# A change to a kernel

A Trainium2 kernel in Tile for eight cores. Each change is traced through the code before it is run; then its result is given, and at the end why.

## The inputs

From the reference program:

~~~python
kernel_name = 'mk_decoder_preln_d1_seqx_r4_0f9587'
~~~

The reference program's inputs, by name, type and shape, before any split over the cores:

~~~text
x: bfloat16 [4, 512, 512]
ctx_512: bfloat16 [4, 512, 128]
L0_attn_wq_w: bfloat16 [512, 512]
L0_attn_wq_b: bfloat16 [512]
L0_attn_wk_w: bfloat16 [512, 128]
L0_attn_wk_b: bfloat16 [128]
L0_attn_wv_w: bfloat16 [512, 128]
L0_attn_wv_b: bfloat16 [128]
L0_attn_o_w: bfloat16 [512, 512]
L0_attn_o_b: bfloat16 [512]
L0_xattn_W: bfloat16 [1, 256]
L0_xattn_b: bfloat16 [1]
L0_ffn_gate_w: bfloat16 [8, 512]
L0_ffn_w1: bfloat16 [8, 512, 704]
L0_ffn_w2: bfloat16 [8, 352, 512]
L0_ffn_sw1: bfloat16 [352, 512]
L0_ffn_sw2: bfloat16 [352, 512]
L0_ffn_sw3: bfloat16 [512, 352]
~~~

## The kernel

This version passes the check below. Parts that the changes do not touch are left out, as marked.

~~~python
import numpy as np
from concourse import bass, mybir
from concourse.libnrt import PhysicalAddress, get_dma_mask_from_physical, logical_to_physical_core_id
BF = mybir.dt.bfloat16
F32 = mybir.dt.float32
AF = mybir.ActivationFunctionType
OP = mybir.AluOpType
ET = mybir.EngineType
NP_BF = mybir.dt.np(BF)
D = 512
T = 512
I = 352
E = 8
CH = ((0, 128), (128, 128), (256, 96))
EPS = 1e-5
def input_shard_spec():
    return {
        "x": (("core_a", "core_b"), None, None),
        "ctx_512": (("core_a", "core_b"), None, None),
    }
def _tables():
    half = 16
    inv = 1.0 / 10000.0 ** (np.arange(half, dtype=np.float32) / half)
    ang = np.arange(T, dtype=np.float32)[:, None] * inv[None, :]
    cos = np.tile(np.cos(ang), (1, 2)).astype(np.float32)
    sin = np.tile(np.sin(ang), (1, 2)).astype(np.float32)
# ... lines 27 to 29 left out
    ident = np.eye(128, dtype=np.float32)
    per_half = []
    for h in range(2):
# ... lines 33 to 35 left out
        per_half.append(np.concatenate([ident, kt, qt, mask], axis=1))
    return np.stack(per_half).astype(NP_BF)
DBGL = []
LASTK = {}
class Clock:
    def __init__(self):
        self.free = {"pe": 1.9, "act": 1.6, "dve": 1.3, "pool": 0.6, "dma": 0.0, "sp": 0.3}
        self.w = {}
        self.r = {}
        self.rd = {}
        self.psum = set()
        self.prev = {}
        self.tags = {}
        self.cols = {}
    def key(self, ap):
        return ap.tensor.name
    def alloc(self, pool_name, bufs, tag, ap):
        lst = self.tags.setdefault((pool_name, tag), [])
        k = self.key(ap)
        if pool_name.startswith("ps"):
            self.psum.add(k)
        if len(lst) >= bufs:
            self.prev[k] = lst[-bufs]
        lst.append(k)
    def slot_free(self, pool_name, bufs, tag):
        lst = self.tags.get((pool_name, tag), [])
        return self.touched(lst[-bufs]) + 0.15 if len(lst) >= bufs else 0.0
    def touched(self, k):
        return max(self.w.get(k, (0.0, ""))[0], self.r.get(k, 0.0))
    def avail(self, ap, eng="pe"):
        t, e = self.w.get(self.key(ap), (0.0, eng))
        if e == eng:
            return t + (0.12 if eng == "dve" else 0.0)
        return t + 0.19
    def op(self, eng, dur, reads, writes, cols=0.0):
        st = self.free[eng]
        for ap in reads:
            st = max(st, self.avail(ap, eng))
            k = self.key(ap)
            if k in self.psum and self.rd.get(k, eng) != eng:
# ... lines 76 to 87 left out
        self.st = st
        self.free[eng] = end
# ... lines 90 to 95 left out
        return end
def _n(ap):
    n = 1
    for d in ap.shape[1:]:
        n *= d
    return n
class Eng:
    def __init__(self, clock, name, real):
        self._c, self._name, self._real = clock, name, real
    def __getattr__(self, fn):
        real = getattr(self._real, fn)
        c, eng = self._c, self._name
        def call(*args, **kw):
            aps = {}
            if args:
# ... lines 111 to 148 left out
class Pool_:
    def __init__(self, clock, name, bufs, real):
        self.c, self.name, self.bufs, self.real = clock, name, bufs, real
    def tile(self, shape, dt, name, tag=None):
        kw = {} if tag is None else {"tag": tag}
        ap = self.real.tile(shape, dt, name=name, **kw)
        self.c.alloc(self.name, self.bufs, tag or name, ap)
        return ap
class Order:
    def __init__(self, clock, filler):
        self.c = clock
        self.streams = []
        self.filler = filler
    def add(self, gen):
        s = [gen, []]
        self.streams.append(s)
        self.step(s)
        return s
    def step(self, s):
        try:
            s[1] = next(s[0]) or []
        except StopIteration:
            self.streams.remove(s)
    def ready(self, s):
        t = 0.0
        for x in s[1]:
            if callable(x):
                t = max(t, x())
            elif isinstance(x, tuple):
                t = max(t, x[0].c.slot_free(x[0].name, x[0].bufs, x[1]))
            else:
                t = max(t, self.c.avail(x))
        return t
    def run(self, until=None):
        while self.streams:
            if until is not None and until():
                return
            now = self.c.free["pe"]
            r = [(self.ready(s), s) for s in self.streams]
            pick = next((s for t, s in r if t <= now + 0.15), None)
            if pick is None:
                t, pick = min(r, key=lambda v: v[0])
                if self.filler is not None and t - now > 0.3:
                    self.filler(t - 0.15)
                self.c.free["pe"] = max(self.c.free["pe"], t)
            self.step(pick)
def kernel(tc, ins, outs):
    nc = tc.nc
    with tc.manual_schedule(engines={ET.PE, ET.Activation, ET.DVE, ET.Pool}):
        _body(tc, nc, ins, outs[0])
def _body(tc, nc, ins, out):
# ... lines 200 to 203 left out
    ck = Clock()
    pe, act, dve, gp = (Eng(ck, n, r) for n, r in (("pe", nc.tensor), ("act", nc.scalar), ("dve", nc.vector), ("pool", nc.gpsimd)))
# ... lines 206 to 213 left out
    ):
        wk, wa = Pool_(ck, "wk", 2, wk_), Pool_(ck, "wa", 8, wa_)
        psS, psM, psG = Pool_(ck, "psS", 2, psS_), Pool_(ck, "psM", 2, psM_), Pool_(ck, "psG", 2, psG_)
        psY = Pool_(ck, "psY", 1, psY_)
        Y0_, Y1_ = (psY, "yp0"), (psY, "yp1")
        S_, M_, G_ = (psS, "S"), (psM, "misc"), (psG, "gu")
        def bank(name, slot=M_, dt=F32, shape=None):
            return slot[0].tile(shape or [128, 512], dt, name=name, tag=slot[1])
        def row(ap):
            return ap.rearrange("(o f) -> o f", o=1)
        def ld(q, out, in_, slow=1.0):
# ... lines 225 to 236 left out
        xs = [sb.tile([128, D], BF, name=f"xs{j}") for j in range(4)]
        ld("sp", xs[0][:], x[0, 0:128, :])
        ld("act", xs[1][:], x[0, 128:256, :])
        htab = sb.tile([128, 128 + 256 + 128 + 64], BF, name="htab")
        ld("sp", htab[:], half_d[bass.ds(half_sp, 1), :, :].rearrange("o p f -> (o p) f"))
        ident = htab[:, 0:128]
        ktab = htab[:, 128:384].rearrange("p (j s d) -> p j s d", j=4, s=2)
        qtab = htab[:, 384:512].rearrange("p (t s d) -> p t s d", t=2, s=2)
        mask = htab[:, 512:576]
        wkv = sb.tile([128, 4, 256], BF, name="wkv")
        ld("act", wkv[:, :, 0:128], ins["L0_attn_wk_w"].rearrange("(k p) f -> p k f", p=128), 2.0)
        ld("sp", wkv[:, :, 128:256], ins["L0_attn_wv_w"].rearrange("(k p) f -> p k f", p=128), 2.0)
        brow = sb.tile([1, 768], BF, name="brow")
        orow = sb.tile([1, 512], BF, name="orow")
        wx = sb.tile([128, 2], BF, name="wx")
        xb = sb.tile([128, 1], BF, name="xb")
# ... lines 253 to 258 left out
        wq_s = sb.tile([128, 4, D], BF, name="wq_s")
# ... lines 260 to 262 left out
        ctxs = sb.tile([128, 4, 128], BF, name="ctxs")
        ld("sp", ctxs[:], ctx[0].rearrange("(j p) d -> p j d", p=128), 2.0)
        xo = sb.tile([128, 2, D], BF, name="xo")
# ... lines 266 to 269 left out
        gate = sb.tile([8, D], BF, name="gate")
        ld("sp", gate[:], ins["L0_ffn_gate_w"][:, :])
        wo_s = sb.tile([128, 4, D], BF, name="wo_s")
        ld("sp", wo_s[:], ins["L0_attn_o_w"].rearrange("(k p) f -> p k f", p=128))
        sw_raw = [sb.tile([128, 3, D], BF, name=f"sw_raw{w}") for w in range(2)]
        for w, nm in enumerate(("L0_ffn_sw1", "L0_ffn_sw2")):
            ld("sp", sw_raw[w][:, 0:2, :], ins[nm][0:256, :].rearrange("(k p) f -> p k f", p=128))
            ld("sp", sw_raw[w][0:96, 2, :], ins[nm][256:352, :])
        sw3_raw = sb.tile([128, 4, I], BF, name="sw3_raw")
# ... lines 279 to 281 left out
        for e in range(E):
            w1.append(sb.tile([128, 4, 2 * I], BF, name=f"w1_{e}"))
            w2.append(sb.tile([128, 3, D], BF, name=f"w2_{e}"))
# ... lines 285 to 287 left out
        warm = sb.tile([128, 512], BF, name="warm")
        nc.vector.memset(warm[:], 0.25)
        ones = sb.tile([1, 128], BF, name="ones")
        nc.vector.memset(ones[:], 1.0)
        mhalf = sb.tile([128, 2], F32, name="mhalf")
        nc.vector.memset(mhalf[:], -0.5)
        vaug = [sb.tile([128, 2, 4, 33], BF, name=f"vaug{t}") for t in range(2)]
        actw = sb.tile([128, 1], F32, name="actw")
        nc.scalar.activation(out=actw[:], in_=mhalf[:, 0:1], func=AF.Exp)
        P = [[sb.tile([128, 2 * t + 2, 4, 128], BF, name=f"P{t}{b}") for b in range(2)] for t in range(2)]
        every = [sb.tile([128, 8, D], BF, name=f"every{t}") for t in range(2)]
        sink = psY.tile([128, D], F32, name="sink", tag="yp1")
        for t in range(2):
            nc.vector.memset(vaug[t][:], 1.0)
        for t in range(2):
            for b in range(2):
                nc.vector.memset(P[t][b][:, 2 * t + 1, :, 0:64], 0.0)
        ck.free["dve"] = 3.1
        ck.free["act"] = 3.1
        def dummies(until):
            while ck.free["pe"] < until and ck.cols.get(int((ck.free["pe"] + 8.6) / 3.4133), 0) < 3200:
                pe.matmul(sink[:, 0:256], warm[:, 0:128], warm[:, 0:256], start=True, stop=True)
        def later(d):
            at = ck.free["pe"] + d
            return lambda: at
        def rstd_of(var_ap, dst, n):
            ve = wk.tile([128, n], F32, name="ve")
            dve.tensor_scalar(out=ve[:], in0=var_ap, scalar1=EPS, scalar2=None, op0=OP.add)
            gp.tensor_tensor(out=dst, in0=ve[:], in1=mhalf[:, 0:n], op=OP.pow)
        xnT = [sb.tile([128, 4, 128], BF, name=f"xnT{j}") for j in range(4)]
        xown = [sb.tile([128, 4, 128], BF, name=f"xown{t}") for t in range(2)]
        kT = [sb.tile([128, 2, 128], BF, name=f"kT{t}") for t in range(2)]
        qT = [sb.tile([128, 4, 128], BF, name=f"qT{t}") for t in range(2)]
        def stage_qkv(t):
            Q_ = (M_, G_)[t]
            st = sb.tile([128, 2, 6], F32, name=f"st{t}")
            mv = sb.tile([128, 2, 2], F32, name=f"mv{t}")
            xns = []
            rs = []
            for jj in range(2):
                yield [xs[2 * t + jj]]
                dve.bn_stats(out=st[:, jj, :], in_=xs[2 * t + jj][:])
                dve.bn_aggr(out=mv[:, jj, :], in_=st[:, jj, :])
                rs.append(wk.tile([128, 1], F32, name=f"rs{jj}"))
                rstd_of(mv[:, jj, 1:2], rs[jj][:], 1)
            for jj in range(2):
                yield [rs[jj]]
                xn = wk.tile([128, D], BF, name="xn")
                dve.tensor_scalar(out=xn[:], in0=xs[2 * t + jj][:], scalar1=mv[:, jj, 0:1], scalar2=rs[jj][:],
                                  op0=OP.subtract, op1=OP.mult)
                xns.append(xn)
            for jj in range(2):
                yield [xns[jj], htab, Q_]
                tp = bank("tp", Q_, BF, [128, 4, 128])
                for k in range(4):
                    pe.transpose(tp[:, k, :], xns[jj][:, k * 128:(k + 1) * 128], ident)
                act.copy(out=xnT[2 * t + jj][:], in_=tp[:])
                dve.tensor_copy(out=xown[t][:, :, jj * 64:(jj + 1) * 64],
                                in_=xnT[2 * t + jj][:].rearrange("p k (h r) -> p k h r", h=2)[:, :, bass.ds(half_dv, 1), :].rearrange("p k h r -> p k (h r)"))
            yield [xnT[2 * t], wkv, brow, Q_]
            kvp = bank("kvp", Q_)
            for jj in range(2):
                yield [xnT[2 * t + jj]]
                for k in range(4):
                    pe.matmul(kvp[:, jj * 256:(jj + 1) * 256], xnT[2 * t + jj][:, k, :], wkv[:, k, :], start=(k == 0), stop=False)
                pe.matmul(kvp[:, jj * 256:(jj + 1) * 256], ones[:], brow[:, 512:768], start=False, stop=True)
            kv4 = kvp[:].rearrange("p (j s f) -> p j s f", j=2, s=2)
            kc = wk.tile([128, 2, 4, 32], BF, name="kc")
            ks = wk.tile([128, 2, 4, 32], BF, name="ks")
            kr = wk.tile([128, 2, 4, 32], BF, name="kr")
            kin = kv4[:, :, 0, :].rearrange("p j (g d) -> p j g d", g=4)
            kt_ = ktab[:, 2 * t:2 * t + 2]
            dve.tensor_tensor(out=kc[:], in0=kin, in1=kt_[:, :, 0:1, :].broadcast_to([128, 2, 4, 32]), op=OP.mult)
            for s_ in range(2):
                dve.tensor_tensor(out=ks[:, :, :, s_ * 16:(s_ + 1) * 16], in0=kin[:, :, :, (1 - s_) * 16:(2 - s_) * 16],
                                  in1=kt_[:, :, 1:2, s_ * 16:(s_ + 1) * 16].broadcast_to([128, 2, 4, 16]), op=OP.mult)
            act.copy(out=vaug[t][:, :, :, 0:32], in_=kv4[:, :, 1, :].rearrange("p j (g d) -> p j g d", g=4))
            dve.tensor_tensor(out=kr[:], in0=kc[:], in1=ks[:], op=OP.add)
            yield [xown[t], wq_s, Q_]
            qp = bank("qp", Q_)
            for k in range(4):
                if k == 2:
                    yield []
                pe.matmul(qp[:], xown[t][:, k, :], wq_s[:, k, :], start=(k == 0), stop=False)
            pe.matmul(qp[:], ones[:], brow[:, 0:512], start=False, stop=True)
            qc = wk.tile([128, 16, 32], BF, name="qc")
            qs = wk.tile([128, 16, 32], BF, name="qs")
            qr = wk.tile([128, 4, 4, 32], BF, name="qr")
            src = qp[:].rearrange("p (h d) -> p h d", h=16)
            dve.tensor_tensor(out=qc[:], in0=src, in1=qtab[:, t, 0:1, :].broadcast_to([128, 16, 32]), op=OP.mult)
            for s_ in range(2):
                dve.tensor_tensor(out=qs[:, :, s_ * 16:(s_ + 1) * 16], in0=src[:, :, (1 - s_) * 16:(2 - s_) * 16],
                                  in1=qtab[:, t, 1:2, s_ * 16:(s_ + 1) * 16].broadcast_to([128, 16, 16]), op=OP.mult)
            dve.tensor_tensor(out=qr[:].rearrange("p c g d -> p g c d"), in0=qc[:].rearrange("p (g c) d -> p g c d", g=4),
                              in1=qs[:].rearrange("p (g c) d -> p g c d", g=4), op=OP.add)
            yield [kr, Q_]
            tk = bank("tk", Q_, BF, [128, 6, 128])
            for jj in range(2):
                pe.transpose(tk[:, jj, :], kr[:, jj].rearrange("p g d -> p (g d)"), ident)
            act.copy(out=kT[t][:], in_=tk[:, 0:2, :])
            yield [qr]
            for c in range(4):
                pe.transpose(tk[:, 2 + c, :], qr[:, c].rearrange("p g d -> p (g d)"), ident)
            dve.tensor_copy(out=qT[t][:], in_=tk[:, 2:6, :])
        scale = 1.0 / float(np.sqrt(np.float32(32)))
        attn = [sb.tile([128, D], BF, name=f"attn{t}") for t in range(2)]
        def stage_attn(t):
            nkb = 2 * t + 2
            mb = mask[:, None, :].broadcast_to([128, 4, 64])
            def pv_of(g):
                Pg = P[t][g % 2]
                pv = bank("pv")
                for c in range(4):
                    for kb in range(nkb):
                        pe.matmul(pv[:, c * 33:(c + 1) * 33], Pg[:, kb, c, :], vaug[kb // 2][:, kb % 2, g, :],
                                  start=(kb == 0), stop=(kb == nkb - 1))
                pv3 = pv[:, 0:132].rearrange("p (c d) -> p c d", c=4)
                rc = wk.tile([128, 4, 1], F32, name="rc")
                dve.reciprocal(out=rc[:], in_=pv3[:, :, 32:33])
                dve.tensor_tensor(out=attn[t][:, g * 128:(g + 1) * 128].rearrange("p (c d) -> p c d", c=4),
                                  in0=pv3[:, :, 0:32], in1=rc[:].broadcast_to([128, 4, 32]), op=OP.mult)
            for g in range(4):
                gp_ = slice(32 * g, 32 * g + 32)
                Pg = P[t][g % 2]
                for kb in range(nkb):
                    yield [kT[kb // 2], qT[t], S_]
                    S = psS.tile([128, 4, 128], F32, name="S", tag="S")
                    diag = kb - 2 * t
                    lo_q = 64 if diag == 1 else 0
                    pe.matmul(S[:, :, lo_q:128], kT[kb // 2][gp_, kb % 2, :], qT[t][gp_, :, lo_q:128], start=True, stop=(diag < 0))
                    if diag >= 0:
                        pe.matmul(S[:, :, diag * 64:diag * 64 + 64], ident, mb, start=False, stop=True)
                    act.activation(out=Pg[:, kb, :, lo_q:128], in_=S[:, :, lo_q:128], func=AF.Exp, scale=scale)
                    if kb == 1 and g > 0:
                        yield [P[t][(g - 1) % 2], M_]
                        pv_of(g - 1)
            yield [P[t][1], M_]
            pv_of(3)
        t2 = [sb.tile([128, D], BF, name=f"t2_{t}") for t in range(2)]
        ctxT = sb.tile([128, 4, 2, 64], BF, name="ctxT")
        gateT = sb.tile([128, 4, 8], BF, name="gateT")
        def stage_sig():
            yield [ctxs, Y0_]
            tp = bank("tpc", Y0_, BF, [128, 4, 128])
            for j in range(4):
                pe.transpose(tp[:, j, :], ctxs[:, j, :], ident)
            act.copy(out=ctxT[:].rearrange("p j h r -> p j (h r)"), in_=tp[:])
            cto = sb.tile([128, 4, 64], BF, name="cto")
            dve.tensor_copy(out=cto[:], in_=ctxT[:, :, bass.ds(half_dv, 1), :].rearrange("p j h r -> p j (h r)"))
            yield [gate, Y0_]
            tg = bank("tg", Y0_, BF, [128, 4, 8])
            for k in range(4):
                pe.transpose(tg[:, k, :], gate[:, k * 128:(k + 1) * 128], ident[0:8, 0:8])
            act.copy(out=gateT[:], in_=tg[:])
            yield [cto, Y0_, wx, xb]
            si = bank("si", Y0_)
            for t in range(2):
                pe.matmul(si[:, t:t + 1], cto[:, 2 * t:2 * t + 2, :].rearrange("p j r -> p (j r)"), wx[:, 0:1], start=True, stop=True)
            bias = sb.tile([128, 2], F32, name="sgb")
            dve.tensor_scalar(out=bias[:], in0=si[:, 0:2], scalar1=xb[:], scalar2=0.5, op0=OP.add, op1=OP.mult)
            yield [Y0_]
            sj = bank("sj", Y0_)
            pe.matmul(sj[:], wx[:, 1:2].broadcast_to([128, 128]), ctxT[:].rearrange("p j h r -> p (j h r)"), start=True, stop=True)
            for t in range(2):
                yield [bias, sj]
                act.activation(out=t2[t][:], in_=sj[:], func=AF.Tanh, bias=bias[:, t:t + 1], scale=0.5)
                gp.tensor_scalar(out=t2[t][:], in0=t2[t][:], scalar1=0.3, scalar2=0.3, op0=OP.mult, op1=OP.add)
        sw1T = sb.tile([128, 4, 2 * I], BF, name="sw1T")
        sw3T = sb.tile([128, 3, D], BF, name="sw3T")
        state = {}
        def idle():
            return min(ck.free["dve"], ck.free["act"]) - 0.2
        def stage_shared_w():
            def evac(**kw):
                if ck.free["dve"] < ck.free["act"]:
                    dve.tensor_copy(**kw)
                else:
                    act.copy(**kw)
            for w in range(2):
                for i, (o, n) in enumerate(CH):
                    yield [sw_raw[w], Y0_, idle]
                    tp = bank("tps", Y0_, BF, [128, 4, 128])
                    for k in range(4):
                        pe.transpose(tp[:, k, 0:n], sw_raw[w][0:n, i, k * 128:(k + 1) * 128], ident[0:n, 0:n])
                    evac(out=sw1T[:, :, w * I + o:w * I + o + n], in_=tp[:, :, 0:n])
            for i, (o, n) in enumerate(CH):
                yield [sw3_raw, Y0_, idle]
                tp = bank("tps3", Y0_, BF, [128, 4, 128])
                for k in range(4):
                    pe.transpose(tp[0:n, k, :], sw3_raw[:, k, o:o + n], ident)
                evac(out=sw3T[0:n, i, :].rearrange("p (k h) -> p k h", k=4), in_=tp[0:n])
            state["shared"] = True
        x2 = [sb.tile([128, D], F32, name=f"x2_{t}") for t in range(2)]
        cc2 = [sb.tile([128, 1], F32, name=f"cc2_{t}") for t in range(2)]
        hT = [sb.tile([128, 4, 128], BF, name=f"hT{t}") for t in range(2)]
        cwb = [sb.tile([128, E, 128], BF, name=f"cwb{t}") for t in range(2)]
        def stage_mid(t):
            yield [xo, M_, orow]
            op = bank("op")
            pe.matmul(op[:], ident, xo[:, t, :], start=True, stop=False)
            pe.matmul(op[:], ones[:], orow[:], start=False, stop=False)
            yield [attn[t], M_]
            tp = bank("tpa", M_, BF, [128, 4, 128])
            for k in range(4):
                pe.transpose(tp[:, k, :], attn[t][:, k * 128:(k + 1) * 128], ident)
            aT = wk.tile([128, 4, 128], BF, name="aT")
            dve.tensor_copy(out=aT[:], in_=tp[:])
            yield [aT, wo_s]
            for k in range(4):
                pe.matmul(op[:], aT[:, k, :], wo_s[:, k, :], start=False, stop=(k == 3))
            x1 = op
            yield [op]
            st = wk.tile([128, 6], F32, name="st2")
            mv = wk.tile([128, 2], F32, name="mv2")
            r = wk.tile([128, 1], F32, name="r2")
            dve.bn_stats(out=st[:], in_=x1[:])
            dve.bn_aggr(out=mv[:], in_=st[:])
            rstd_of(mv[:, 1:2], r[:], 1)
            yield [r, t2[t]]
            a = wk.tile([128, 1], F32, name="a2")
            dve.tensor_scalar(out=a[:], in0=r[:], scalar1=0.4, scalar2=1.0, op0=OP.mult, op1=OP.add)
            dve.scalar_tensor_tensor(out=x2[t][:], in0=x1[:], scalar=a[:], in1=t2[t][:], op0=OP.mult, op1=OP.add)
            st3 = wk.tile([128, 6], F32, name="st3")
            mv3 = wk.tile([128, 2], F32, name="mv3")
            r3 = wk.tile([128, 1], F32, name="r3")
            dve.bn_stats(out=st3[:], in_=x2[t][:])
            dve.bn_aggr(out=mv3[:], in_=st3[:])
            rstd_of(mv3[:, 1:2], r3[:], 1)
            dve.tensor_scalar(out=cc2[t][:], in0=r[:], scalar1=mv[:, 0:1], scalar2=-0.4, op0=OP.mult, op1=OP.mult)
            yield [r3]
            hi = wk.tile([128, D], BF, name="hi")
            dve.tensor_scalar(out=hi[:], in0=x2[t][:], scalar1=mv3[:, 0:1], scalar2=r3[:], op0=OP.subtract, op1=OP.mult)
            yield [hi, M_]
            tph = bank("tph", M_, BF, [128, 4, 128])
            for k in range(4):
                pe.transpose(tph[:, k, :], hi[:, k * 128:(k + 1) * 128], ident)
            act.copy(out=hT[t][:], in_=tph[:])
            state[f"h{t}"] = True
            lo = wk.tile([128, D], BF, name="lo")
            xf = wk.tile([128, D], F32, name="xf")
            dve.tensor_scalar(out=xf[:], in0=x2[t][:], scalar1=mv3[:, 0:1], scalar2=r3[:], op0=OP.subtract, op1=OP.mult)
            dve.tensor_tensor(out=lo[:], in0=xf[:], in1=hi[:], op=OP.subtract)
            yield [lo, M_]
            tpl = bank("tpl", M_, BF, [128, 4, 128])
            for k in range(4):
                pe.transpose(tpl[:, k, :], lo[:, k * 128:(k + 1) * 128], ident)
            loT = wk.tile([128, 4, 128], BF, name="loT")
            dve.tensor_copy(out=loT[:], in_=tpl[:])
            yield [loT, hT[t], gateT, M_]
            lg = bank("lg")
            for k in range(4):
                pe.matmul(lg[:, 0:8], hT[t][:, k, :], gateT[:, k, :], start=(k == 0), stop=False)
            for k in range(4):
                pe.matmul(lg[:, 0:8], loT[:, k, :], gateT[:, k, :], start=False, stop=(k == 3))
            yield [lg]
            mx = wk.tile([128, 8], F32, name="mx")
            dve.max(out=mx[:], in_=lg[:, 0:8])
            nmx = wk.tile([128, 1], F32, name="nmx")
            dve.tensor_scalar(out=nmx[:], in0=mx[:, 0:1], scalar1=-1.0, scalar2=None, op0=OP.mult)
            ex = wk.tile([128, 8], F32, name="ex")
            se = wk.tile([128, 1], F32, name="se")
            act.activation(out=ex[:], in_=lg[:, 0:8], func=AF.Exp, bias=nmx[:], scale=1.0, accum_out=se[:])
            yield [se]
            rse = wk.tile([128, 1], F32, name="rse")
            dve.reciprocal(out=rse[:], in_=se[:])
            sc = wk.tile([128, 8], F32, name="sc")
            dve.tensor_scalar(out=sc[:], in0=ex[:], scalar1=rse[:], scalar2=None, op0=OP.mult)
            ms = wk.tile([128, 8], F32, name="ms")
            dve.max(out=ms[:], in_=sc[:])
            den = wk.tile([128, 1], F32, name="den")
            dve.tensor_scalar(out=den[:], in0=ms[:, 0:1], scalar1=ms[:, 1:2], scalar2=1e-20, op0=OP.add, op1=OP.add)
            dve.reciprocal(out=den[:], in_=den[:])
            mk = wk.tile([128, 8], F32, name="mk")
            dve.tensor_scalar(out=mk[:], in0=sc[:], scalar1=ms[:, 1:2], scalar2=den[:], op0=OP.is_ge, op1=OP.mult)
            cw = wk.tile([128, 8], BF, name="cw")
            dve.scalar_tensor_tensor(out=cw[:], in0=sc[:], scalar=0.5, in1=mk[:], op0=OP.mult, op1=OP.mult)
            for hf in range(2):
                yield [cw, M_]
                cb = bank("cb")
                for e in range(4):
                    pe.matmul(cb[:, e * 128:(e + 1) * 128], cw[:, hf * 4 + e:hf * 4 + e + 1].broadcast_to([128, 128]), ident,
                              start=True, stop=True)
                act.copy(out=cwb[t][:, hf * 4:hf * 4 + 4, :], in_=cb[:].rearrange("p (e q) -> p e q", e=4))
            state[f"cw{t}"] = True
        def w_in(e):
            return sw1T if e == E else w1[e]
        def w_out(e):
            return sw3T if e == E else w2[e]
        oS = [sb.tile([128, D], BF, name=f"oS{t}") for t in range(2)]
        def stage_ffn(t, es):
            yp = None
            jobs = []
            for a in range(0, len(es), 2):
# ... lines 581 to 588 left out
            def scale_act(job, ac, n):
                as_ = wa.tile([128, 256], BF, name="as_")
                for s_, (e, i) in enumerate(job):
                    sl = slice(s_ * 128, (s_ + 1) * 128)
                    if e == E:
                        gp.tensor_scalar(out=as_[0:n, sl], in0=ac[0:n, sl], scalar1=0.5, scalar2=None, op0=OP.mult)
                    else:
                        gp.tensor_tensor(out=as_[0:n, sl], in0=ac[0:n, sl], in1=cwb[t][0:n, e, :], op=OP.mult)
                ready.append((job, as_, n))
            def down(job, as_, n):
                nonlocal n_down, yp
                if yp is None:
                    yp = psY.tile([128, D], F32, name=f"yacc{t}", tag=f"yp{t}")
                for s_, (e, i) in enumerate(job):
                    pe.matmul(yp[:], as_[0:n, s_ * 128:(s_ + 1) * 128], w_out(e)[0:n, i, :],
                              start=(n_down == 0), stop=(n_down == total - 1))
                    n_down += 1
            def flush():
                while unscaled and (f"cw{t}" in state or all(e == E for e, _ in unscaled[0][0])):
                    scale_act(*unscaled.pop(0))
            for job in jobs:
                while len(unscaled) >= 7:
                    yield [later(0.3)]
                    flush()
                yield [G_, hT[t]] + [w_in(e) for e, _ in job]
                gu = bank("gu", G_)
                n = CH[job[0][1]][1]
                for s_, (e, i) in enumerate(job):
                    o = CH[i][0]
                    for part in range(2):
                        if s_ + part > 0:
                            yield []
                        dst = gu[0:n, part * 256 + s_ * 128:part * 256 + (s_ + 1) * 128]
                        for k in range(4):
                            pe.matmul(dst, w_in(e)[:, k, part * I + o:part * I + o + n], hT[t][:, k, :],
                                      start=(k == 0), stop=(k == 3))
                yield [gu]
                w = 128 * len(job)
                th = wk.tile([128, 256], BF, name="th")
                act.activation(out=th[0:n, 0:w], in_=gu[0:n, 0:w], func=AF.Tanh, scale=0.5)
                sg = wk.tile([128, 256], F32, name="sg")
                dve.scalar_tensor_tensor(out=sg[0:n, 0:w], in0=th[0:n, 0:w], scalar=1.0, in1=gu[0:n, 0:w], op0=OP.add, op1=OP.mult)
                ac = wa.tile([128, 256], BF, name="ac")
                dve.tensor_tensor(out=ac[0:n, 0:w], in0=sg[0:n, 0:w], in1=gu[0:n, 256:256 + w], op=OP.mult)
                unscaled.append((job, ac, n))
                flush()
                while ready and ck.avail(ready[0][1]) <= ck.free["pe"] + 0.1 and ck.avail(w_out(ready[0][0][-1][0])) <= ck.free["pe"]:
                    yield [ready[0][1]]
                    down(*ready.pop(0))
# ... lines 638 to 667 left out
        def chain(t):
            yield from stage_qkv(t)
            if t == 1:
                yield [lambda: 0.0 if "h0" in state else 1.0e6]
            yield from stage_attn(t)
            yield from stage_mid(t)
        def clear():
            for t in range(2):
                ev = every[t][:].rearrange("p e f -> p (e f)").bitcast(F32)
                for q in range(4):
                    yield [lambda: ck.free["pool"] + 0.6]
                    gp.memset(ev[:, q * 512:(q + 1) * 512], 0.0)
            state["clear"] = True
# ... lines 681 to 697 left out
~~~

## The check

Each version is built for the chip and then run in the instruction-level simulator with its race detector on. The run must end, and the outputs must be finite and agree with the reference within bounds. A version can fail by a data race, a semaphore race, a deadlock, NaN or inf, wrong values, a read of memory that it has not written, or a refusal by the build. The simulator fills memory that was never written with NaN and refuses most reads of bytes that still belong to an earlier tile. Tile gives a tile its slot at its first write; tiles of one tag take their slots in the order in which the code first writes them, while other ready work may be reordered; a deadlock over slots is found when the kernel is built. The race detector takes semaphore waits and drains, with what follows from them, as order. Queue order serves between TensorE's matmuls and transposes, except in the row-tile case below; on another engine it does not order a compute instruction's write after an earlier compute instruction's read, whatever the distance. It also counts as data races, when nothing orders them, two engines on one PSUM bank and 32-partition quadrant, reads included; two matmuls from different row tiles of one tiling mode into one bank and quadrant; and two Pool instructions in which different Q7 cores both read or both write the same 16 partitions, the cores being counted from each operand's start partition. A wait on an engine's compute instruction covers its earlier compute instructions. Most reads of SBUF or PSUM bytes last written under another tensor's name are refused, padding included.

## Change 1, to the kernel above

~~~diff
--- before.py
+++ after.py
@@ -44,6 +44,7 @@
         self.r = {}
         self.rd = {}
         self.psum = set()
+        self.held = set()
         self.prev = {}
         self.tags = {}
         self.cols = {}
@@ -59,7 +60,13 @@
         lst.append(k)
     def slot_free(self, pool_name, bufs, tag):
         lst = self.tags.get((pool_name, tag), [])
+        if len(lst) >= bufs and lst[-bufs] in self.held:
+            return 1.0e6
         return self.touched(lst[-bufs]) + 0.15 if len(lst) >= bufs else 0.0
+    def hold(self, ap):
+        self.held.add(self.key(ap))
+    def drop(self, ap):
+        self.held.discard(self.key(ap))
     def touched(self, k):
         return max(self.w.get(k, (0.0, ""))[0], self.r.get(k, 0.0))
     def avail(self, ap, eng="pe"):
@@ -185,7 +192,7 @@
                 return
             now = self.c.free["pe"]
             r = [(self.ready(s), s) for s in self.streams]
-            pick = next((s for t, s in r if t <= now + 0.15), None)
+            pick = next((s for t, s in r if t <= now + 0.04), None)
             if pick is None:
                 t, pick = min(r, key=lambda v: v[0])
                 if self.filler is not None and t - now > 0.3:
@@ -307,6 +314,18 @@
         def dummies(until):
             while ck.free["pe"] < until and ck.cols.get(int((ck.free["pe"] + 8.6) / 3.4133), 0) < 3200:
                 pe.matmul(sink[:, 0:256], warm[:, 0:128], warm[:, 0:256], start=True, stop=True)
+        def evac(out, in_):
+            n = _n(out)
+            ta = max(ck.free["act"], ck.avail(in_, "act")) + n * 0.83e-3
+            td = max(ck.free["dve"], ck.avail(in_, "dve")) + n * 0.55e-3
+            if ta < td:
+                act.copy(out=out, in_=in_)
+            else:
+                dve.tensor_copy(out=out, in_=in_)
+        def DV_():
+            return ck.free["dve"] - 0.1
+        def AC_():
+            return ck.free["act"] - 0.1
         def later(d):
             at = ck.free["pe"] + d
             return lambda: at
@@ -323,72 +342,102 @@
             st = sb.tile([128, 2, 6], F32, name=f"st{t}")
             mv = sb.tile([128, 2, 2], F32, name=f"mv{t}")
             xns = []
-            rs = []
-            for jj in range(2):
-                yield [xs[2 * t + jj]]
-                dve.bn_stats(out=st[:, jj, :], in_=xs[2 * t + jj][:])
-                dve.bn_aggr(out=mv[:, jj, :], in_=st[:, jj, :])
-                rs.append(wk.tile([128, 1], F32, name=f"rs{jj}"))
-                rstd_of(mv[:, jj, 1:2], rs[jj][:], 1)
-            for jj in range(2):
-                yield [rs[jj]]
-                xn = wk.tile([128, D], BF, name="xn")
-                dve.tensor_scalar(out=xn[:], in0=xs[2 * t + jj][:], scalar1=mv[:, jj, 0:1], scalar2=rs[jj][:],
-                                  op0=OP.subtract, op1=OP.mult)
-                xns.append(xn)
+            if t == 0:
+                rs = []
+                for jj in range(2):
+                    yield [xs[jj]]
+                    dve.bn_stats(out=st[:, jj, :], in_=xs[jj][:])
+                    dve.bn_aggr(out=mv[:, jj, :], in_=st[:, jj, :])
+                    rs.append(wk.tile([128, 1], F32, name=f"rs{jj}"))
+                    rstd_of(mv[:, jj, 1:2], rs[jj][:], 1)
+                for jj in range(2):
+                    yield [rs[jj]]
+                    xn = sb.tile([128, D], BF, name=f"xn{jj}")
+                    dve.tensor_scalar(out=xn[:], in0=xs[jj][:], scalar1=mv[:, jj, 0:1], scalar2=rs[jj][:],
+                                      op0=OP.subtract, op1=OP.mult)
+                    xns.append(xn)
+            else:
+                sm, nm, ss, ve, rr, nr = (sb.tile([128, 2], F32, name=f"ln1_{q}") for q in range(6))
+                for jj in range(2):
+                    yield [xs[2 + jj], AC_]
+                    xn = sb.tile([128, D], BF, name=f"xn{2 + jj}")
+                    act.activation(out=xn[:], in_=xs[2 + jj][:], func=AF.Identity, accum_out=sm[:, jj:jj + 1])
+                    xns.append(xn)
+                gp.tensor_scalar(out=nm[:], in0=sm[:], scalar1=-1.0 / D, scalar2=None, op0=OP.mult)
+                for jj in range(2):
+                    yield [nm, AC_]
+                    act.activation(out=xns[jj][:], in_=xs[2 + jj][:], func=AF.Square, bias=nm[:, jj:jj + 1], accum_out=ss[:, jj:jj + 1])
+                gp.tensor_scalar(out=ve[:], in0=ss[:], scalar1=1.0 / D, scalar2=EPS, op0=OP.mult, op1=OP.add)
+                gp.tensor_tensor(out=rr[:], in0=ve[:], in1=mhalf[:], op=OP.pow)
+                gp.tensor_tensor(out=nr[:], in0=nm[:], in1=rr[:], op=OP.mult)
+                for jj in range(2):
+                    yield [nr, AC_]
+                    act.activation(out=xns[jj][:], in_=xs[2 + jj][:], func=AF.Identity, bias=nr[:, jj:jj + 1], scale=rr[:, jj:jj + 1])
             for jj in range(2):
                 yield [xns[jj], htab, Q_]
                 tp = bank("tp", Q_, BF, [128, 4, 128])
                 for k in range(4):
                     pe.transpose(tp[:, k, :], xns[jj][:, k * 128:(k + 1) * 128], ident)
-                act.copy(out=xnT[2 * t + jj][:], in_=tp[:])
+                evac(xnT[2 * t + jj][:], tp[:])
+                yield [xnT[2 * t + jj], DV_]
                 dve.tensor_copy(out=xown[t][:, :, jj * 64:(jj + 1) * 64],
                                 in_=xnT[2 * t + jj][:].rearrange("p k (h r) -> p k h r", h=2)[:, :, bass.ds(half_dv, 1), :].rearrange("p k h r -> p k (h r)"))
-            yield [xnT[2 * t], wkv, brow, Q_]
+            yield [xown[t], wq_s, Q_]
+            qp = bank("qp", Q_)
+            ck.hold(qp)
+            for k in range(4):
+                if k == 2:
+                    yield []
+                pe.matmul(qp[:], xown[t][:, k, :], wq_s[:, k, :], start=(k == 0), stop=False)
+            pe.matmul(qp[:], ones[:], brow[:, 0:512], start=False, stop=True)
+            yield [wkv, brow, Q_]
             kvp = bank("kvp", Q_)
+            ck.hold(kvp)
             for jj in range(2):
-                yield [xnT[2 * t + jj]]
+                yield []
                 for k in range(4):
                     pe.matmul(kvp[:, jj * 256:(jj + 1) * 256], xnT[2 * t + jj][:, k, :], wkv[:, k, :], start=(k == 0), stop=False)
                 pe.matmul(kvp[:, jj * 256:(jj + 1) * 256], ones[:], brow[:, 512:768], start=False, stop=True)
+            qc = wk.tile([128, 16, 32], BF, name="qc")
+            qs = wk.tile([128, 16, 32], BF, name="qs")
+            qr = wk.tile([128, 4, 4, 32], BF, name="qr")
+            src = qp[:].rearrange("p (h d) -> p h d", h=16)
+            yield [qp, DV_]
+            dve.tensor_tensor(out=qc[:], in0=src, in1=qtab[:, t, 0:1, :].broadcast_to([128, 16, 32]), op=OP.mult)
+            for s_ in range(2):
+                yield [DV_]
+                dve.tensor_tensor(out=qs[:, :, s_ * 16:(s_ + 1) * 16], in0=src[:, :, (1 - s_) * 16:(2 - s_) * 16],
+                                  in1=qtab[:, t, 1:2, s_ * 16:(s_ + 1) * 16].broadcast_to([128, 16, 16]), op=OP.mult)
+            ck.drop(qp)
+            yield [DV_]
+            dve.tensor_tensor(out=qr[:].rearrange("p c g d -> p g c d"), in0=qc[:].rearrange("p (g c) d -> p g c d", g=4),
+                              in1=qs[:].rearrange("p (g c) d -> p g c d", g=4), op=OP.add)
             kv4 = kvp[:].rearrange("p (j s f) -> p j s f", j=2, s=2)
             kc = wk.tile([128, 2, 4, 32], BF, name="kc")
             ks = wk.tile([128, 2, 4, 32], BF, name="ks")
             kr = wk.tile([128, 2, 4, 32], BF, name="kr")
             kin = kv4[:, :, 0, :].rearrange("p j (g d) -> p j g d", g=4)
             kt_ = ktab[:, 2 * t:2 * t + 2]
+            yield [kvp, DV_]
             dve.tensor_tensor(out=kc[:], in0=kin, in1=kt_[:, :, 0:1, :].broadcast_to([128, 2, 4, 32]), op=OP.mult)
             for s_ in range(2):
                 dve.tensor_tensor(out=ks[:, :, :, s_ * 16:(s_ + 1) * 16], in0=kin[:, :, :, (1 - s_) * 16:(2 - s_) * 16],
                                   in1=kt_[:, :, 1:2, s_ * 16:(s_ + 1) * 16].broadcast_to([128, 2, 4, 16]), op=OP.mult)
+            yield [DV_]
+            dve.tensor_tensor(out=kr[:], in0=kc[:], in1=ks[:], op=OP.add)
+            ck.drop(kvp)
             act.copy(out=vaug[t][:, :, :, 0:32], in_=kv4[:, :, 1, :].rearrange("p j (g d) -> p j g d", g=4))
-            dve.tensor_tensor(out=kr[:], in0=kc[:], in1=ks[:], op=OP.add)
-            yield [xown[t], wq_s, Q_]
-            qp = bank("qp", Q_)
-            for k in range(4):
-                if k == 2:
-                    yield []
-                pe.matmul(qp[:], xown[t][:, k, :], wq_s[:, k, :], start=(k == 0), stop=False)
-            pe.matmul(qp[:], ones[:], brow[:, 0:512], start=False, stop=True)
-            qc = wk.tile([128, 16, 32], BF, name="qc")
-            qs = wk.tile([128, 16, 32], BF, name="qs")
-            qr = wk.tile([128, 4, 4, 32], BF, name="qr")
-            src = qp[:].rearrange("p (h d) -> p h d", h=16)
-            dve.tensor_tensor(out=qc[:], in0=src, in1=qtab[:, t, 0:1, :].broadcast_to([128, 16, 32]), op=OP.mult)
-            for s_ in range(2):
-                dve.tensor_tensor(out=qs[:, :, s_ * 16:(s_ + 1) * 16], in0=src[:, :, (1 - s_) * 16:(2 - s_) * 16],
-                                  in1=qtab[:, t, 1:2, s_ * 16:(s_ + 1) * 16].broadcast_to([128, 16, 16]), op=OP.mult)
-            dve.tensor_tensor(out=qr[:].rearrange("p c g d -> p g c d"), in0=qc[:].rearrange("p (g c) d -> p g c d", g=4),
-                              in1=qs[:].rearrange("p (g c) d -> p g c d", g=4), op=OP.add)
-            yield [kr, Q_]
+            yield [qr, Q_]
             tk = bank("tk", Q_, BF, [128, 6, 128])
+            ck.hold(tk)
+            for c in range(4):
+                pe.transpose(tk[:, 2 + c, :], qr[:, c].rearrange("p g d -> p (g d)"), ident)
+            yield [kr]
             for jj in range(2):
                 pe.transpose(tk[:, jj, :], kr[:, jj].rearrange("p g d -> p (g d)"), ident)
-            act.copy(out=kT[t][:], in_=tk[:, 0:2, :])
-            yield [qr]
-            for c in range(4):
-                pe.transpose(tk[:, 2 + c, :], qr[:, c].rearrange("p g d -> p (g d)"), ident)
             dve.tensor_copy(out=qT[t][:], in_=tk[:, 2:6, :])
+            dve.tensor_copy(out=kT[t][:], in_=tk[:, 0:2, :])
+            ck.drop(tk)
         scale = 1.0 / float(np.sqrt(np.float32(32)))
         attn = [sb.tile([128, D], BF, name=f"attn{t}") for t in range(2)]
         def stage_attn(t):
@@ -427,55 +476,52 @@
         ctxT = sb.tile([128, 4, 2, 64], BF, name="ctxT")
         gateT = sb.tile([128, 4, 8], BF, name="gateT")
         def stage_sig():
-            yield [ctxs, Y0_]
-            tp = bank("tpc", Y0_, BF, [128, 4, 128])
+            yield [ctxs, G_]
+            tp = bank("tpc", G_, BF, [128, 4, 128])
             for j in range(4):
                 pe.transpose(tp[:, j, :], ctxs[:, j, :], ident)
-            act.copy(out=ctxT[:].rearrange("p j h r -> p j (h r)"), in_=tp[:])
+            evac(ctxT[:].rearrange("p j h r -> p j (h r)"), tp[:])
             cto = sb.tile([128, 4, 64], BF, name="cto")
             dve.tensor_copy(out=cto[:], in_=ctxT[:, :, bass.ds(half_dv, 1), :].rearrange("p j h r -> p j (h r)"))
-            yield [gate, Y0_]
-            tg = bank("tg", Y0_, BF, [128, 4, 8])
+            yield [gate, G_]
+            tg = bank("tg", G_, BF, [128, 4, 8])
             for k in range(4):
                 pe.transpose(tg[:, k, :], gate[:, k * 128:(k + 1) * 128], ident[0:8, 0:8])
             act.copy(out=gateT[:], in_=tg[:])
-            yield [cto, Y0_, wx, xb]
-            si = bank("si", Y0_)
+            yield [cto, G_, wx, xb]
+            si = bank("si", G_)
             for t in range(2):
                 pe.matmul(si[:, t:t + 1], cto[:, 2 * t:2 * t + 2, :].rearrange("p j r -> p (j r)"), wx[:, 0:1], start=True, stop=True)
             bias = sb.tile([128, 2], F32, name="sgb")
             dve.tensor_scalar(out=bias[:], in0=si[:, 0:2], scalar1=xb[:], scalar2=0.5, op0=OP.add, op1=OP.mult)
-            yield [Y0_]
-            sj = bank("sj", Y0_)
+            yield [G_]
+            sj = bank("sj", G_)
+            ck.hold(sj)
             pe.matmul(sj[:], wx[:, 1:2].broadcast_to([128, 128]), ctxT[:].rearrange("p j h r -> p (j h r)"), start=True, stop=True)
             for t in range(2):
                 yield [bias, sj]
                 act.activation(out=t2[t][:], in_=sj[:], func=AF.Tanh, bias=bias[:, t:t + 1], scale=0.5)
                 gp.tensor_scalar(out=t2[t][:], in0=t2[t][:], scalar1=0.3, scalar2=0.3, op0=OP.mult, op1=OP.add)
+            ck.drop(sj)
         sw1T = sb.tile([128, 4, 2 * I], BF, name="sw1T")
         sw3T = sb.tile([128, 3, D], BF, name="sw3T")
         state = {}
         def idle():
             return min(ck.free["dve"], ck.free["act"]) - 0.2
         def stage_shared_w():
-            def evac(**kw):
-                if ck.free["dve"] < ck.free["act"]:
-                    dve.tensor_copy(**kw)
-                else:
-                    act.copy(**kw)
             for w in range(2):
                 for i, (o, n) in enumerate(CH):
                     yield [sw_raw[w], Y0_, idle]
                     tp = bank("tps", Y0_, BF, [128, 4, 128])
                     for k in range(4):
                         pe.transpose(tp[:, k, 0:n], sw_raw[w][0:n, i, k * 128:(k + 1) * 128], ident[0:n, 0:n])
-                    evac(out=sw1T[:, :, w * I + o:w * I + o + n], in_=tp[:, :, 0:n])
+                    evac(sw1T[:, :, w * I + o:w * I + o + n], tp[:, :, 0:n])
             for i, (o, n) in enumerate(CH):
                 yield [sw3_raw, Y0_, idle]
                 tp = bank("tps3", Y0_, BF, [128, 4, 128])
                 for k in range(4):
                     pe.transpose(tp[0:n, k, :], sw3_raw[:, k, o:o + n], ident)
-                evac(out=sw3T[0:n, i, :].rearrange("p (k h) -> p k h", k=4), in_=tp[0:n])
+                evac(sw3T[0:n, i, :].rearrange("p (k h) -> p k h", k=4), tp[0:n])
             state["shared"] = True
         x2 = [sb.tile([128, D], F32, name=f"x2_{t}") for t in range(2)]
         cc2 = [sb.tile([128, 1], F32, name=f"cc2_{t}") for t in range(2)]
@@ -484,6 +530,7 @@
         def stage_mid(t):
             yield [xo, M_, orow]
             op = bank("op")
+            ck.hold(op)
             pe.matmul(op[:], ident, xo[:, t, :], start=True, stop=False)
             pe.matmul(op[:], ones[:], orow[:], start=False, stop=False)
             yield [attn[t], M_]
@@ -491,22 +538,23 @@
             for k in range(4):
                 pe.transpose(tp[:, k, :], attn[t][:, k * 128:(k + 1) * 128], ident)
             aT = wk.tile([128, 4, 128], BF, name="aT")
-            dve.tensor_copy(out=aT[:], in_=tp[:])
+            evac(aT[:], tp[:])
             yield [aT, wo_s]
             for k in range(4):
                 pe.matmul(op[:], aT[:, k, :], wo_s[:, k, :], start=False, stop=(k == 3))
             x1 = op
-            yield [op]
+            yield [op, DV_]
             st = wk.tile([128, 6], F32, name="st2")
             mv = wk.tile([128, 2], F32, name="mv2")
             r = wk.tile([128, 1], F32, name="r2")
             dve.bn_stats(out=st[:], in_=x1[:])
             dve.bn_aggr(out=mv[:], in_=st[:])
             rstd_of(mv[:, 1:2], r[:], 1)
-            yield [r, t2[t]]
+            yield [r, t2[t], DV_]
             a = wk.tile([128, 1], F32, name="a2")
             dve.tensor_scalar(out=a[:], in0=r[:], scalar1=0.4, scalar2=1.0, op0=OP.mult, op1=OP.add)
             dve.scalar_tensor_tensor(out=x2[t][:], in0=x1[:], scalar=a[:], in1=t2[t][:], op0=OP.mult, op1=OP.add)
+            ck.drop(op)
             st3 = wk.tile([128, 6], F32, name="st3")
             mv3 = wk.tile([128, 2], F32, name="mv3")
             r3 = wk.tile([128, 1], F32, name="r3")
@@ -514,32 +562,35 @@
             dve.bn_aggr(out=mv3[:], in_=st3[:])
             rstd_of(mv3[:, 1:2], r3[:], 1)
             dve.tensor_scalar(out=cc2[t][:], in0=r[:], scalar1=mv[:, 0:1], scalar2=-0.4, op0=OP.mult, op1=OP.mult)
-            yield [r3]
+            yield [r3, DV_]
             hi = wk.tile([128, D], BF, name="hi")
             dve.tensor_scalar(out=hi[:], in0=x2[t][:], scalar1=mv3[:, 0:1], scalar2=r3[:], op0=OP.subtract, op1=OP.mult)
             yield [hi, M_]
             tph = bank("tph", M_, BF, [128, 4, 128])
             for k in range(4):
                 pe.transpose(tph[:, k, :], hi[:, k * 128:(k + 1) * 128], ident)
-            act.copy(out=hT[t][:], in_=tph[:])
+            evac(hT[t][:], tph[:])
             state[f"h{t}"] = True
             lo = wk.tile([128, D], BF, name="lo")
             xf = wk.tile([128, D], F32, name="xf")
+            yield [DV_]
             dve.tensor_scalar(out=xf[:], in0=x2[t][:], scalar1=mv3[:, 0:1], scalar2=r3[:], op0=OP.subtract, op1=OP.mult)
+            yield [DV_]
             dve.tensor_tensor(out=lo[:], in0=xf[:], in1=hi[:], op=OP.subtract)
             yield [lo, M_]
             tpl = bank("tpl", M_, BF, [128, 4, 128])
             for k in range(4):
                 pe.transpose(tpl[:, k, :], lo[:, k * 128:(k + 1) * 128], ident)
             loT = wk.tile([128, 4, 128], BF, name="loT")
-            dve.tensor_copy(out=loT[:], in_=tpl[:])
+            evac(loT[:], tpl[:])
             yield [loT, hT[t], gateT, M_]
             lg = bank("lg")
+            ck.hold(lg)
             for k in range(4):
                 pe.matmul(lg[:, 0:8], hT[t][:, k, :], gateT[:, k, :], start=(k == 0), stop=False)
             for k in range(4):
                 pe.matmul(lg[:, 0:8], loT[:, k, :], gateT[:, k, :], start=False, stop=(k == 3))
-            yield [lg]
+            yield [lg, DV_]
             mx = wk.tile([128, 8], F32, name="mx")
             dve.max(out=mx[:], in_=lg[:, 0:8])
             nmx = wk.tile([128, 1], F32, name="nmx")
@@ -547,7 +598,8 @@
             ex = wk.tile([128, 8], F32, name="ex")
             se = wk.tile([128, 1], F32, name="se")
             act.activation(out=ex[:], in_=lg[:, 0:8], func=AF.Exp, bias=nmx[:], scale=1.0, accum_out=se[:])
-            yield [se]
+            ck.drop(lg)
+            yield [se, DV_]
             rse = wk.tile([128, 1], F32, name="rse")
             dve.reciprocal(out=rse[:], in_=se[:])
             sc = wk.tile([128, 8], F32, name="sc")
@@ -567,7 +619,7 @@
                 for e in range(4):
                     pe.matmul(cb[:, e * 128:(e + 1) * 128], cw[:, hf * 4 + e:hf * 4 + e + 1].broadcast_to([128, 128]), ident,
                               start=True, stop=True)
-                act.copy(out=cwb[t][:, hf * 4:hf * 4 + 4, :], in_=cb[:].rearrange("p (e q) -> p e q", e=4))
+                evac(cwb[t][:, hf * 4:hf * 4 + 4, :], cb[:].rearrange("p (e q) -> p e q", e=4))
             state[f"cw{t}"] = True
         def w_in(e):
             return sw1T if e == E else w1[e]
@@ -612,6 +664,7 @@
                     flush()
                 yield [G_, hT[t]] + [w_in(e) for e, _ in job]
                 gu = bank("gu", G_)
+                ck.hold(gu)
                 n = CH[job[0][1]][1]
                 for s_, (e, i) in enumerate(job):
                     o = CH[i][0]
@@ -622,14 +675,16 @@
                         for k in range(4):
                             pe.matmul(dst, w_in(e)[:, k, part * I + o:part * I + o + n], hT[t][:, k, :],
                                       start=(k == 0), stop=(k == 3))
-                yield [gu]
+                yield [gu, AC_]
                 w = 128 * len(job)
                 th = wk.tile([128, 256], BF, name="th")
                 act.activation(out=th[0:n, 0:w], in_=gu[0:n, 0:w], func=AF.Tanh, scale=0.5)
                 sg = wk.tile([128, 256], F32, name="sg")
+                yield [th, DV_]
                 dve.scalar_tensor_tensor(out=sg[0:n, 0:w], in0=th[0:n, 0:w], scalar=1.0, in1=gu[0:n, 0:w], op0=OP.add, op1=OP.mult)
                 ac = wa.tile([128, 256], BF, name="ac")
                 dve.tensor_tensor(out=ac[0:n, 0:w], in0=sg[0:n, 0:w], in1=gu[0:n, 256:256 + w], op=OP.mult)
+                ck.drop(gu)
                 unscaled.append((job, ac, n))
                 flush()
                 while ready and ck.avail(ready[0][1]) <= ck.free["pe"] + 0.1 and ck.avail(w_out(ready[0][0][-1][0])) <= ck.free["pe"]:
~~~

### Trace

1. The diff, in order.
   - `Clock` gains `held`, `hold`, `drop`; `slot_free` returns 1.0e6 for a held oldest tile. `Order.run` uses 0.04 instead of 0.15.
   - `evac`, `DV_`, `AC_` become helpers in `_body`.
   - `stage_qkv`: block 0 keeps bn_stats; block 1 uses ScalarE sums (`ln1_0..5`, `xn0..3` in `sb`). `qp` now precedes `kvp`; `tk` takes the query transposes first. All are in `Q_` (misc for t=0, gu for t=1).
   - `stage_sig` moves from `Y0_` to `G_`.
   - `stage_shared_w` uses the shared `evac`.
   - `stage_mid` holds `op` and `lg`, adds yields and uses `evac`.
   - `stage_ffn` holds `gu` and yields between the Tanh and the product.

2. The helpers. `evac(out, in_)` compares two floats and issues one `act.copy` or one `dve.tensor_copy`. Both engines may read PSUM, and the outputs are bf16 tiles in SBUF. `_n` needs only `.shape`. All call sites pass two positional arguments, including the three in the shared weights. `idle`, `DV_` and `AC_` are callables, which `ready` accepts. Whichever engine is chosen, Tile records the access, so no order is lost.

3. Layer norm of block 1, by numbers. Identity with `accum_out=sm[:, jj:jj+1]` gives the sum of 512 elements. `nm` = -sum/512. Square with bias `nm` gives the sum of (x-mean)². `ve` = ss/512 + 1e-5, `rr` = ve^-0.5, `nr` = -mean·rstd. The last Identity computes `rr*x + nr`, the normalized value. The Trainium skill gives ACTIVATE as func(scale·in + bias), with scale and bias allowed as [128,1] pointers and an fp32 accumulator. GpSimd touches only SBUF tiles here. `sm` has both columns written before `nm` reads it, `ss` both before `ve`. `xns[jj]` is overwritten three times on ScalarE, and its only reader, the transpose, comes in code after the last write. The values hold.

4. Could an `xn` tile be lost? Formerly there were two `wk` slots under one tag; now four named `sb` tiles exist, each with its own memory. Growth is 2 KiB per partition plus six 8-byte tiles, padded; small.

5. Swapped matmuls in `stage_qkv`. `qp` closes its group with the bias row; `kvp` has two column halves, each group finished before the next `start`. So `first_mm` clearing the bank's bits in the second half leaves finished data intact. `xnT[2t]` and `xnT[2t+1]` are both copied before `xown` is full, so `kvp` has its data although the yields no longer name `xnT`. `tk[:, 2:6]` and `tk[:, 0:2]` are all written before both copies. `vaug[t]` columns 0:32 are written before `stage_attn(t)` starts within the same chain. Right.

6. PSUM order. New pairs are DVE reading `kvp` and then ScalarE reading it for `vaug`, and DVE or ScalarE in `evac`. These are ordinary tile accesses in one bank; Tile serializes two engines in one bank. No manual semaphores are involved. The race suspicion closes.

7. Slots across yields. Tiles read only before the next yield need no hold: `tp`, `S`, `pv`, `tpc`, `tg`, `si`, `tps`, `tps3`, `tpa`, `tph`, `tpl`, `cb`. Of the misc and gu tiles, these are read after a yield: `qp`, `kvp`, `tk`, `sj`, `op`, `lg`, `gu`, and each is held across its yields. For `gu` the last read is `in1=gu[0:n, 256:256 + w]`, just before `ck.drop(gu)`. For `op` it is the `x2` instruction. For `lg` it is the Exp. For `sj` it is the second Tanh. Every drop is placed after the last reader.

8. Does a holder need a second slot of its own tag? `op` with `tpa`: misc list [.., op], `lst[-2]` is an older tile; free. `qp` with `kvp`: list [tp, qp], `lst[-2]` = tp, already copied. Both then fill the tag until drop, and `tk` comes after both drops. `gu`, `sj`, `lg` ask for nothing while held.

9. What if another stream allocates between? In misc during `stage_qkv(0)` nobody else is there: chain 1 uses `G_` and waits for `h0` before its attention. In `G_`, `stage_sig` and `stage_qkv(1)` share. Sequence [sj, qp]: `kvp` waits for `sj`, whose stream needs no slot, so it drops. Sequence [qp, tpc]: `kvp` sees `lst[-2]` = qp, held by its own stream, and `stage_sig` sees the same, so both give 1.0e6.

10. Following that sequence. Chain 0 would then run on, and `yield [r, t2[t], DV_]` does not stop it, because `avail` returns 0.0 for an unwritten tile; `t2[0]` would be read before its Tanh. This needs `stage_sig` to win a step between `qp` and `kvp`. After `qp` starts, chain 1's yields are `[]` and `[wkv, brow, Q_]`. The first is ready at once. The second needs an evacuated tile and weights that arrive early, so only a stream ahead in the list can slip in. The order of `add` calls and the DMA times are in left-out lines (681 to 697, 253 to 262). Block 1 first needs three ScalarE passes and Pool steps, by which time a `stage_sig` whose context has arrived would often be finished. The fault is possible but not shown.

11. Would [qp, X] on its own lock the machine? The `kvp` matmul would wait for a slot, at the latest that of `qp`, whose DVE reads depend on `qp` matmuls already issued; no cycle on the queues. For `op` with a foreign tile before `tpa` there could be one, but chain 1 stays behind `h0` while chain 0's `op` is live, and chain 0's tail is short against the attention of chain 1.

12. `wk` tiles across new yields. `th`: at most two live, since both `gu` slots bound the streams that have passed the allocation. `qc`, `kc`, `qr`, `kr`: one per chain, two slots. `hi`, `xf`, `lo`, `r2`: one per chain, two slots. No third tile waits on an unread first one. The `wa` limit `len(unscaled) >= 7` is untouched, with the rest of `stage_ffn` partly left out.

13. `stage_sig` on `G_`: the banks are the same shapes ([128,512] F32 or bf16 pieces), and `gateT`, `cto`, `bias`, `t2` keep their writers and names. Leaving `Y0_` only loosens the shared-weight transposes and the `yacc0` bank.

14. Weighing. No arithmetic, operand or bank fault was found. The riskiest new access is the sharing of `G_` by `qp`/`kvp` of block 1 and `stage_sig`, with the unguarded `t2[t]` read behind it. The immediate `yield []` and the evacuated `tp` at `yield [wkv, brow, Q_]` make an intrusion unlikely. The forecast is a pass, with a read of unwritten `t2` or a slot deadlock as the remaining risk.

Verdict before the run: it passes the check (chance of passing: 69 in 100).

### Result

The version passed the check.

## Why change 1 passed

A near version deadlocked:

~~~text
concourse.bass_interp.DeadlockException: Deadlock detected!
Tile gu_631 (needed by I-632, InstMatmult from kernel.py::140) is waiting for a slot of tag 'gu' (without tag= or offset=, a tile's tag is its name) of pool 'psG' (bufs=2); all of that tag's slots are held by kvp_615, qp_596.
If the tiles on a line above must be live at the same time, raise bufs= for their tag or give some of them another tag.
Core 0, ins I-633, InstMatmult from kernel.py::140 deadlocked waiting for instruction I-632, InstMatmult from kernel.py::140 to start in instruction I-633
[cut]
~~~

From that version to this one (the hunks that bear on the fault; 9 others are left out):

~~~diff
--- before.py
+++ after.py
@@ -45,4 +45,5 @@
         self.rd = {}
         self.psum = set()
+        self.held = set()
         self.prev = {}
         self.tags = {}
@@ -60,5 +61,11 @@
     def slot_free(self, pool_name, bufs, tag):
         lst = self.tags.get((pool_name, tag), [])
+        if len(lst) >= bufs and lst[-bufs] in self.held:
+            return 1.0e6
         return self.touched(lst[-bufs]) + 0.15 if len(lst) >= bufs else 0.0
+    def hold(self, ap):
+        self.held.add(self.key(ap))
+    def drop(self, ap):
+        self.held.discard(self.key(ap))
     def touched(self, k):
         return max(self.w.get(k, (0.0, ""))[0], self.r.get(k, 0.0))
@@ -378,4 +385,5 @@
             yield [xown[t], wq_s, Q_]
             qp = bank("qp", Q_)
+            ck.hold(qp)
             for k in range(4):
                 if k == 2:
@@ -385,4 +393,5 @@
             yield [wkv, brow, Q_]
             kvp = bank("kvp", Q_)
+            ck.hold(kvp)
             for jj in range(2):
                 yield []
@@ -400,4 +409,5 @@
                 dve.tensor_tensor(out=qs[:, :, s_ * 16:(s_ + 1) * 16], in0=src[:, :, (1 - s_) * 16:(2 - s_) * 16],
                                   in1=qtab[:, t, 1:2, s_ * 16:(s_ + 1) * 16].broadcast_to([128, 16, 16]), op=OP.mult)
+            ck.drop(qp)
             yield [DV_]
             dve.tensor_tensor(out=qr[:].rearrange("p c g d -> p g c d"), in0=qc[:].rearrange("p (g c) d -> p g c d", g=4),
@@ -416,7 +426,9 @@
             yield [DV_]
             dve.tensor_tensor(out=kr[:], in0=kc[:], in1=ks[:], op=OP.add)
+            ck.drop(kvp)
             act.copy(out=vaug[t][:, :, :, 0:32], in_=kv4[:, :, 1, :].rearrange("p j (g d) -> p j g d", g=4))
             yield [qr, Q_]
             tk = bank("tk", Q_, BF, [128, 6, 128])
+            ck.hold(tk)
             for c in range(4):
                 pe.transpose(tk[:, 2 + c, :], qr[:, c].rearrange("p g d -> p (g d)"), ident)
~~~

The weak place is `G_`, two slots shared by `stage_qkv(1)`, `stage_sig` and `stage_ffn`. Change 1 spreads the DVE reads of `qp` and `kvp` over yields such as `yield [qp, DV_]`, so another stream may step in while both slots are full and unread.

Without holds, `slot_free` judges a slot by `self.touched(lst[-bufs])`, the last access issued so far. A `qp` with only its matmuls issued then looks free soon after them. The near run shows the result: `gu_631` needed a slot while "all of that tag's slots are held by kvp_615, qp_596".

The first `gu` matmul stood on the TensorE queue before the reads that free `qp`. The cut message does not print the closing edge. Likely a DVE instruction that needs later TensorE output, such as `sg` reading `gu`, was queued ahead of those reads.

The passing version closes this with `if len(lst) >= bufs and lst[-bufs] in self.held: return 1.0e6`, with `ck.hold(qp)` and `ck.hold(kvp)`, and with drops placed at the last reads. The deciding rule comes from message and code: a tile's first write waits for a slot, so a request queued before the slot's old readers can lock the queues. The near version built no program, so nothing reached a chip.

The trace in hindsight. The forecast was right. Step 7 decided it: the misc and gu tiles read after a yield are held.

Step 9 is incomplete: "In `G_`, `stage_sig` and `stage_qkv(1)` share". `stage_ffn` allocates `gu` there too, and it is the waiter in the message. Step 7's "Every drop is placed after the last reader" is false: `ck.drop(kvp)` stands before the `vaug` copy, harmless because no yield lies between. Step 3's "overwritten three times" is false: three writes, two overwrites. Step 2's "the three in the shared weights" is false: `stage_shared_w` has two `evac` calls. Step 6 is wrong to call DVE and then ScalarE reading `kvp` a new pair: the code before the change has both reads.

Step 11's "no cycle on the queues" ignores DVE instructions queued ahead of the `qp` reads, so it proves too little. Steps 10 and 11 rest on unseen stream order and guesses about timing. The pass shows that the early `t2` read and the `op` cycle did not fail this version.

To carry over. When a code-order scheduler gains yields between a PSUM tile's write and its reads, list every stream that allocates from that tag and check that the slot test refuses a tile whose reads are not yet issued.
